# A change to a kernel

A Trainium2 kernel in raw Bass. Each change is traced through the code before it is run; then its result is given, and at the end why.

## The inputs

The reference program's inputs, by name, type and shape:

~~~text
x: float32 [8, 512, 512]
ctx_1024: float32 [8, 77, 512]
L0_xattn_Wq: float32 [512, 512]
L0_xattn_bq: float32 [512]
L0_xattn_Wk: float32 [512, 512]
L0_xattn_bk: float32 [512]
L0_xattn_Wv: float32 [512, 512]
L0_xattn_bv: float32 [512]
L0_xattn_Wo: float32 [512, 512]
L0_xattn_bo: float32 [512]
L0_ffn_ln1_weight: float32 [512]
L0_ffn_ln1_bias: float32 [512]
L0_ffn_ln2_weight: float32 [512]
L0_ffn_ln2_bias: float32 [512]
L0_ffn_qkv_weight: float32 [768, 512]
L0_ffn_proj_weight: float32 [512, 512]
L0_ffn_router_weight: float32 [512, 8]
L0_ffn_moe_w1: float32 [8, 512, 1024]
L0_ffn_moe_w2: float32 [8, 1024, 512]
~~~

## The kernel

This version passes the check below. Parts that the changes do not touch are left out, as marked.

~~~python
from contextlib import ExitStack
import concourse.bass as bass
from concourse import mybir
F32 = mybir.dt.float32
F32R = mybir.dt.float32r
I32 = mybir.dt.int32
F16 = mybir.dt.float16
ALU = mybir.AluOpType
ACT = mybir.ActivationFunctionType
X = mybir.AxisListType.X
P = 128
S = 8
L = 512
D = 512
KT = D // P
H = 16
DH = D // H
SK = 77
NKV = 4
# ... lines 20 to 22 left out
NT = S * NC
N = S * L
E = 8
# ... lines 26 to 29 left out
NBLK = E * BPE
GB = 2
GPE = BPE // GB
# ... lines 33 to 36 left out
TB = 32
FX = 7
# ... lines 39 to 66 left out
def need(engine, sem, value):
    if not isinstance(value, int) or value > 0:
        engine.wait_ge(sem, value)
def need_apart(engine, *waits):
    waits = [(sem, v if isinstance(v, int) else engine.to_reg(v)) for sem, v in waits]
    if not all(isinstance(v, int) for _, v in waits):
# ... lines 73 to 77 left out
def build(nc, a, out):
    x2d = a["x"].rearrange("b l d -> (b l) d")
# ... lines 80 to 83 left out
    with whole:
# ... lines 85 to 109 left out
        with main:
            build_main(nc, a, x2d, mid, out2d, z2d, small, logits, tops, choice, rows, weights, groups, keeper(main), sem)
# ... lines 112 to 114 left out
LP = 4
FF = LP + 10
STEPS = NT + FF + 6
EARLY_LOW = FF + 1
KEY_BANKS = (6, 7, 0, 1, 2, 3, 4, 5)
# ... lines 120 to 128 stand in the diff
    return i - lag if 0 <= i - lag < NT else None
# ... lines 130 to 142 stand in the diff
    return [job for job in jobs if job[1] is not None]
def own_bank(kind, t, j):
    if kind == "q":
# ... lines 146 to 152 stand in the diff
def psum_plan():
    place, ousted, user, turn = {}, {}, [None] * 8, [0, 3]
    def take(job, banks):
        place[job] = banks[0]
# ... lines 157 to 159 left out
    for n in range(8):
        take(("key", n, 0), [KEY_BANKS[n]])
# ... lines 162 to 165 left out
        for kind, t, j, half in psum_jobs(i):
# ... lines 167 to 174 left out
def build_main(nc, a, x2d, mid, out2d, z2d, small, logits, tops, choice, row_table, weights, groups, sb, sem):
    ident, ln1w, ln1b, ln2w, ln2b, bq, bk, mask, blocks, tmask = (
        small[n] for n in ("ident", "ln1w", "ln1b", "ln2w", "ln2b", "bq", "bk", "mask", "blocks", "tmask"))
    wr = small["wr"].rearrange("p (k e) -> p k e", e=E)
    wq = [sb("wq_hi", [P, KT, D], F32R), sb("wq_lo", [P, KT, D], F32R)]
    wo = [sb("wo_hi", [P, KT, D], F32R), sb("wo_lo", [P, KT, D], F32R)]
    kT = sb("kT", [P, KT, S * SK])
    va = sb("va", [SK, S, H, DH])
    bo = sb("bo", [P, D])
    xa = sb("xa", [P, 3, D])
    xc = sb("xc", [P, 2, D])
    xT = [sb("xT_hi", [P, KT, 2 * P], F32R), sb("xT_lo", [P, KT, 2 * P], F32R)]
    qT = sb("qT", [P, KT, 2 * P])
    pr = sb("pr", [P, 2, 4, 4, SK])
    pT = sb("pT", [SK, 4, 4, P])
# ... lines 190 to 195 stand in the diff
    expo = sb("expo", [P, 2])
    fx = sb("fx", [P, FX, D])
# ... lines 198 to 200 left out
    shared_space = sb("ctx_then_block", [P, KT * S * SK + KT * D])
# ... lines 202 to 211 left out
    cT = part(0, [KT, S * SK])
    rv = part(KT * S * SK, [KT, D])
# ... lines 214 to 216 left out
    hq, kbd = part(3072, [NKV, P]), part(3584, [NKV, 4, TB])
    vn = part(4096, [2, P])
    vbd = sb("vbd", [P, NKV, 4, DH])
    stage = fx[:, FX - 1, :]
    bv = vbd[:, :, :, :].rearrange("p g j d -> p (g j d)")
    rk = h1[:, :, 0:D]
    rpj = h1[:, :, 0:D]
    rq = fx[:, 0:4, :]
    rqkv = fx[:, 0:6, :].rearrange("p a d -> p (a d)").rearrange("p (k n) -> p k n", k=KT)
# ... lines 226 to 238 left out
    with main_psum:
        ps = main_psum.enter_context(nc.psum_tensor("main_ps", [P, 8, 512], F32))
        small_in, wv_in, wq_in, wo_in, qkv_in, pj_in, bias_in, tok_in = (
            sem(n) for n in ("small_in", "wv_in", "wq_in", "wo_in", "qkv_in", "pj_in", "bias_in", "tok_in"))
        keys_in = [sem(f"keys_in{k}") for k in range(KT)]
        xa_in = [sem(f"xa_in{n}") for n in range(3)]
        xc_in = [sem(f"xc_in{n}") for n in range(2)]
        fx_in = [sem(f"fx_in{n}") for n in range(FX)]
# ... lines 247 to 253 stand in the diff
                 "o2_mm ao_done a_hi a_lo pj_mm h0_done h1_done stat_h rstd_h z2_done base_done z2t_mm y2_done "
                 "lg_mm lg_evac cleared dve_link pool_link "
# ... lines 256 to 258 left out
        va_in = [sem(f"va_in{b}") for b in range(VB)]
        place, ousted = psum_plan()
        read_out = {
# ... lines 262 to 265 left out
            "s": lambda t, j: (s["shifted"], 2 * t + 2),
            "pv": lambda t, j: (s["o_lo"], t + 1), "z2t": lambda t, j: (s["y2_done"], 4 * t + 4),
            "pj": lambda t, j: (s["h1_done"], t + 1), "p2t": lambda t, j: (s["p2t_evac"], t + 1),
            "qkv": lambda t, j: (s["k_turned" if j else "q_turned"], t + 1),
            "lg": lambda t, j: (s["lg_evac"], t + 1), "wo": lambda t, j: (s["x2_done"], t + 1),
        }
        def bank(kind, t, j=0):
# ... lines 273 to 279 stand in the diff
            first = (f // 8) * P + (f % 8) * 16 + 4 * j
            return dram.rearrange("(s l) d -> s l d", l=L)[:, first:first + 4, :]
# ... lines 282 to 285 left out
        def split_matmuls(pe, dst, lhs, rhs):
            for k in range(KT):
                for n, (l, r) in enumerate(PASSES):
                    last = pe.matmul(dst, lhs(l, k), rhs(r, k), start=k == 0 and n == 0,
                                     stop=k == KT - 1 and n == 2)
            return last
        def parts(ap):
            return ap.rearrange("p (k n) -> p k n", k=KT)
        def value_rows(b):
            found = []
            for seq in range(S):
                first, end = max(seq * SK, P * b), min((seq + 1) * SK, P * (b + 1))
                if first < end:
                    found.append((seq, first - P * b, first - seq * SK, end - first))
            return found
        def weight_piece(i):
            n = i - 3
# ... lines 303 to 310 stand in the diff
        def _(sp):
            def load_x(t):
                need(sp, s["xt_mm"], t - 2)
                sp.dma_start(xa[:, t % 3, :], x2d[row0(t):row0(t) + P, :]).then_inc(xa_in[t % 3], 16)
            for k in range(KT):
                sp.dma_start(cT[:, k, :], a["ctx_columns"][:, k, :]).then_inc(keys_in[k], 16)
                sp.dma_start(rk[:, k, :], a["wk_rows"][:, k, :]).then_inc(keys_in[k], 16)
# ... lines 318 to 323 left out
            sp.dma_start(rv, a["wv_rows"]).then_inc(wv_in, 16)
            sp.dma_start(ro, a["wo_rows"]).then_inc(wo_in, 16)
            sp.wait_ge(s["wq_lo"], 1)
            sp.dma_start(rqkv, a["qkv_rows"]).then_inc(qkv_in, 16)
            sp.wait_ge(s["key_mm"], 8)
            sp.dma_start(rpj, a["proj_rows"]).then_inc(pj_in, 16)
# ... lines 330 to 345 stand in the diff
                    for j in range(4):
                        sp.dma_start(block_rows(z2d, f, j), h1[TB * j:TB * (j + 1), f % 4, :])\
# ... lines 348 to 355 left out
                if t is not None:
                    sp.wait_ge(s["x2_done"], t + 1)
                    sp.dma_start(mid[row0(t):row0(t) + P, :], x2[:, t % 2, :]).then_inc(x2_out[t % 2], 16)
# ... lines 359 to 381 left out
        def _(pool):
# ... lines 383 to 410 left out
            for i in range(STEPS):
# ... lines 412 to 428 left out
                if i == 2:
                    pool.wait_ge(s["wo_hi"], 1)
                    pool.tensor_tensor(wo[1][:, :, :], ro, wo[0][:, :, :].bitcast(F32), ALU.subtract)\
                        .then_inc(s["wo_lo"], 1)
                f = tile(i, FF)
                if f is not None:
                    pool.wait_ge(s["z_hi"], f + 1)
                    need(pool, s["qkv_mm"], 2 * (f - 1))
# ... lines 437 to 443 stand in the diff
                    shape = [P, NKV, 4, DH]
                    pool.tensor_tensor(vbd[:, :, :, :],
                                       bc(vn[:, f % 2, :].rearrange("p (g d) -> p g d", g=NKV), 2, shape),
                                       blocks.unsqueeze(1).unsqueeze(3).to_broadcast(shape), ALU.mult)\
                        .then_inc(s["v_spread"], 1)
                t = tile(i, LP)
                if t is not None:
                    pool.wait_ge(bias_in, 32)
                    pool.wait_ge(xc_in[t % 2], 16 * (t // 2 + 1))
                    pool.tensor_tensor(xc[:, t % 2, :], xc[:, t % 2, :], bo[:, :], ALU.add).then_inc(s["bias_x"], 1)
# ... lines 454 to 483 left out
                if piece is not None:
                    n, raw, halves, _ = piece
                    pool.wait_ge(s["piece_hi"], n + 1)
                    pool.tensor_tensor(halves[1], raw, halves[0].bitcast(F32), ALU.subtract).then_inc(s["piece_lo"], 1)
                if i == 11:
                    pool.wait_ge(s["val_mm"], VB)
                    pool.memset(kbd, 0.0).then_inc(s["cleared"], 1)
                if i == LATE:
                    pool.wait_ge(s["x2_done"], NT)
                    pool.memset(groups["xg"][:, :, :, :], 0.0).then_inc(s["xg_cleared"], 1)
                for j in FIRST_PIECES.get(i - 1, ()):
                    if j < 6:
                        weights["low"](pool, 0, 0, j)
            pool.wait_ge(s["xg_cleared"], 1)
        @block.scalar
        def _(act):
            def norm_x(t):
# ... lines 501 to 506 stand in the diff
            act.activation(wq[0][:, :, :], rq, ACT.Copy).then_inc(s["wq_hi"], 1)
            def exponentials(i):
                t = tile(i, 2)
                if t is not None:
                    for half in range(2):
# ... lines 512 to 517 stand in the diff
                    act.wait_ge(s["pv_mm"], t + 1)
                    need(act, s["wo_mm"], t)
                    act.activation(oT[0][:, :, :], parts(bank("pv", t)), ACT.Copy).then_inc(s["o_hi"], 1)
            act.dma_start(x2[0:TB, 0, 0:P], a["token_sel"]).then_inc(tok_in, 16)
            act.dma_start(x2[0:TB, 1, :], a["token_mask"]).then_inc(tok_in, 16)
# ... lines 523 to 534 stand in the diff
                    act.activation(token_mask[:, :], x2[0:TB, 1, :], ACT.Copy).then_inc(s["tok_done"], 1)
                    act.wait_ge(wo_in, 16)
                    act.activation(wo[0][:, :, :], ro, ACT.Copy).then_inc(s["wo_hi"], 1)
                t = tile(i, LP)
                if t is not None:
                    for j in range(4):
                        act.wait_ge(s["pt_mm"], 4 * t + j + 1)
                        need(act, s["pv_mm"], t)
# ... lines 543 to 548 stand in the diff
                if f is not None:
                    act.wait_ge(s["p2t_mm"], f + 1)
                    need(act, s["o2_mm"], f)
                    act.activation(p2T, parts(bank("p2t", f)), ACT.Copy).then_inc(s["p2t_evac"], 1)
                if i % 2 == 0 and tile(i, 2) is not None:
                    t = tile(i, 2)
                    act.wait_ge(small_in, 16)
                    for m in range(KT):
                        if m % 2 == 0:
                            act.wait_ge(s["q_mm"], t + m // 2 + 1)
# ... lines 559 to 562 left out
                if f is not None:
# ... lines 564 to 566 left out
                    for k in range(KT):
                        act.activation(y[:, k, :], bank("zt", f)[:, k * P:(k + 1) * P], ACT.Identity,
                                       bias=ln1b[:, k:k + 1], scale=ln1w[:, k:k + 1]).then_inc(s["y_done"], 1)
                    act.wait_ge(s["y_done"], 4 * f + 4)
                    need(act, s["qkv_mm"], 2 * (f - 1))
                    act.activation(zT[f % 2][0][:, :, :], y, ACT.Copy).then_inc(s["z_hi"], 1)
# ... lines 573 to 576 left out
                if f is not None:
# ... lines 578 to 580 left out
                    need(act, s["piece_lo"], 8)
                    act.activation(h1[:, f % 4, 0:D], fx[:, f % FX, :], ACT.Identity, bias=shift[:, f % 8:f % 8 + 1],
                                   scale=rf[:, f % 8, 1:2]).then_inc(s["h0_done"], 1)
                f = tile(i, FF + 2)
                if f is not None:
                    act.wait_ge(s["s2_sub"], f + 1)
                    act.activation(p2, p2, ACT.Exp, scale=SCALE).then_inc(s["exp2"], 1)
                f = tile(i, FF + 3)
                if f is not None:
                    act.wait_ge(s["ao_done"], f + 1)
                    need(act, s["pj_mm"], f)
                    act.activation(aT[0][:, :, :], parts(ao), ACT.Copy).then_inc(s["a_hi"], 1)
# ... lines 593 to 597 left out
                if f is not None:
                    act.wait_ge(s["lg_mm"], f + 1)
                    act.activation(logits[:, f, :], bank("lg", f)[:, 0:E], ACT.Copy).then_inc(s["lg_evac"], 1)
                f = tile(i, FF + 1)
# ... lines 602 to 608 stand in the diff
                f = tile(i, FF + 4)
                if f is not None:
                    act.wait_ge(s["z2t_mm"], f + 1)
                    need(act, s["lg_mm"], f)
                    for k in range(KT):
                        act.activation(y2[:, k, :], bank("z2t", f)[:, k * P:(k + 1) * P], ACT.Identity,
                                       bias=ln2b[:, k:k + 1], scale=ln2w[:, k:k + 1]).then_inc(s["y2_done"], 1)
# ... lines 616 to 636 left out
        def _(dve):
# ... lines 638 to 643 left out
            def stats_x(t):
                dve.wait_ge(xa_in[t % 3], 16 * (t // 3 + 1))
                need(dve, s["stat_x"], t)
                need(dve, s["rstd_x"], t - 1)
                stats(xa[:, t % 3, :], bnx, mvx[:, t % 2, :]).then_inc(s["stat_x"], 1)
# ... lines 649 to 651 left out
            def choose(a, b, third):
                shape = [P, b - a, E]
                ranked = bc(ranks, 1, shape)
                some = equal[:, 0:b - a, :]
                left = rest[:, a:b, :]
                def at_top(k, src):
                    return dve.tensor_tensor(some, src, tops[:, a:b, k:k + 1].to_broadcast(shape), ALU.is_equal)
                def lowest(k):
                    chained(dve.tensor_tensor(some, some, ranked, ALU.mult))
                    chained(dve.tensor_reduce(first[:, k, a:b], some, X, ALU.max))
                def mark(k):
                    return dve.tensor_tensor(hot[:, k, a:b, :], bc(first[:, k, a:b], 2, shape), ranked, ALU.is_equal)
                if third in (0, None):
                    dve.wait_ge(s["consts_done"], 1)
                    chained(at_top(0, logits[:, a:b, :]))
                    lowest(0)
                if third in (1, None):
                    chained(mark(0))
                    chained(dve.scalar_tensor_tensor(left, hot[:, 0, a:b, :], HUGE, logits[:, a:b, :], ALU.mult, ALU.add))
                    chained(at_top(1, left))
                if third in (2, None):
                    lowest(1)
                    chained(mark(1))
                    dve.tensor_tensor(choice["both"][:, a:b, :], hot[:, 0, a:b, :], hot[:, 1, a:b, :], ALU.add)\
                       .then_inc(s["counted"], 1)
# ... lines 677 to 719 left out
            def write_rows():
                table = ps[:, place["table", 0, 0], 0:NBLK]
                empty, negative, token = (choice[c] for c in ("empty", "negative", "token"))
                dve.wait_ge(s["tabled"], 2 * NT // BATCH)
                dve.tensor_scalar(negative, table, 0.0, N / 2.0 - 1, ALU.is_lt, ALU.add)
                chained(dve.tensor_scalar(empty, table, 0.0, 2.0 * N - (N / 2.0 - 1), ALU.is_equal, ALU.mult))
# ... lines 726 to 733 stand in the diff
            def take_keys(first, end):
                for n in range(first, end):
                    m, h = divmod(n, 2)
                    dve.wait_ge(s["key_mm"], n + 1)
                    dve.tensor_scalar(kT[:, m, h * HC:(h + 1) * HC], bank("key", n)[:, 0:HC], bk[:, m:m + 1], None,
                                      ALU.add).then_inc(s["key_done"], 1)
            def low_attended(i):
                t = tile(i, LP + 1)
                if t is not None:
                    dve.wait_ge(s["o_hi"], t + 1)
                    dve.tensor_tensor(oT[1][:, :, :], parts(bank("pv", t)), oT[0][:, :, :].bitcast(F32),
                                      ALU.subtract).then_inc(s["o_lo"], 1)
# ... lines 746 to 750 left out
                    dve.tensor_tensor(xT[1][:, :, half], parts(bank("xt", t)), xT[0][:, :, half].bitcast(F32),
                                      ALU.subtract).then_inc(s["xt_lo"], 1)
            take_keys(0, 6)
            def norm_z(i):
                f = tile(i, FF - 1)
                if f is not None:
                    dve.wait_ge(s["rstd_f"], f + 1)
                    dve.wait_ge(s["val_mm"], VB)
                    need(dve, s["zt_mm"], f)
                    dve.tensor_scalar(z, fx[:, f % FX, :], mvf[:, f % 2, 0:1], rf[:, f % 8, 0:1],
                                      ALU.subtract, ALU.mult).then_inc(s["z_done"], 1)
# ... lines 762 to 767 left out
            for i in range(STEPS):
                if i == 2:
                    take_keys(6, 8)
                if i == 0 or i > EARLY_LOW + 1:
# ... lines 772 to 782 stand in the diff
                    dve.wait_ge(s["pj_mm"], f + 1)
                    dve.tensor_tensor(h1[:, f % 4, 0:D], bank("pj", f), h1[:, f % 4, 0:D], ALU.add)\
# ... lines 785 to 788 left out
                if t is not None and i > EARLY_LOW:
                    stats_x(t)
                t = tile(i, LP + 1)
                if t is not None:
                    dve.wait_ge(s["wo_mm"], t + 1)
                    dve.wait_ge(s["bias_x"], t + 1)
                    dve.wait_ge(s["tok_done"], 1)
                    need(dve, x2_out[t % 2], 16 * (t // 2))
                    dve.tensor_tensor(x2[:, t % 2, :], bank("wo", t), xc[:, t % 2, :], ALU.add)\
                       .then_inc(s["x2_done"], 1)
# ... lines 799 to 801 left out
                if f is not None:
                    dve.wait_ge(s["s2_mm"], f + 1)
                    scores = bank("s2", f).rearrange("p (b k) -> p b k", b=16)
                    need(dve, s["p2t_mm"], f)
                    if i <= LATE:
# ... lines 807 to 809 left out
                f = tile(i, FF + 3)
                if f is not None:
# ... lines 812 to 819 stand in the diff
                        dve.wait_ge(va_in[b - 1], 16 * len(value_rows(b - 1)))
                    n = min(P, S * SK - P * b)
                    dve.tensor_tensor(stage[0:n, :], bank("val", b)[0:n, :], bv[0:n, :], ALU.add)\
                       .then_inc(s["val_done"], 1)
                t = tile(i, 2)
                if t is not None:
                    dve.wait_ge(s["s_mm"], t + 1)
                    dve.wait_ge(s["wo_lo"], 1)
# ... lines 828 to 834 left out
                if f is not None:
                    dve.wait_ge(s["a_hi"], f + 1)
                    dve.tensor_tensor(aT[1][:, :, :], parts(ao), aT[0][:, :, :].bitcast(F32),
                                      ALU.subtract).then_inc(s["a_lo"], 1)
                if t is not None:
                    need(dve, s["pt_mm"], 4 * (t - 1))
                    for half in range(2):
                        if i <= FF and half == (0 if t < S else 1):
                            sooner(i + 1)
                        dve.tensor_tensor(pr[:, t % 2, 2 * half:2 * half + 2, :, :],
                                          scores[:, 2 * half:2 * half + 2, :, :],
                                          bc(nm[:, 8 * half:8 * half + 8].rearrange("p (b g) -> p b g", b=2), 3,
                                             [P, 2, 4, SK]), ALU.add).then_inc(s["shifted"], 1)
                f = tile(i, FF + 4)
                if f is not None:
                    dve.wait_ge(s["rstd_h"], f + 1)
# ... lines 851 to 856 stand in the diff
                    need(dve, s["shared2"], f - 1)
                    chained(dve.tensor_reduce(den2[:, :], p2, X, ALU.add))
# ... lines 859 to 869 stand in the diff
                                               bank("qkv", f, 1)[rows, 0:P].rearrange("p (g d) -> p g d", g=NKV))
                    k_turn.then_inc(s["k_turned"], 1)
# ... lines 872 to 875 left out
                if f is not None:
                    dve.wait_ge(s["lg_evac"], f + 1)
                    chained(dve.max(tops[:, f, :], logits[:, f, :]))
                    need(dve, s["gap_exp"], f - 1)
# ... lines 880 to 885 stand in the diff
                    later(i + 1)
                t = tile(i, -1)
                if t is not None and 0 < i <= EARLY_LOW:
                    stats_x(t)
# ... lines 890 to 907 left out
        def _(pe):
            def transposes(kind, t, src):
                bank_free(pe, kind, t)
                for k in range(KT):
                    last = pe.transpose(bank(kind, t)[:, k * P:(k + 1) * P], src[:, k * P:(k + 1) * P], ident)
                return last
# ... lines 914 to 919 stand in the diff
                if a == 0:
                    bank_free(pe, "place", 0)
                pe.wait_ge(s["counted"], batches)
                for f in range(a, b):
# ... lines 924 to 926 left out
                        pe.matmul(places[:, f + 1:NT, :], same_seq, bc(both, 1, [P, NT - 1 - f, E]), start=False,
                                  stop=False)
# ... lines 929 to 945 stand in the diff
                if tp is not None:
                    for b in range(4):
                        pe.wait_ge(s["shared"], 2 * tp + b // 2 + 1)
                        bank_free(pe, "pt", tp, b)
                        for g in range(4):
                            last = pe.transpose(bank("pt", tp, b)[0:SK, g * P:(g + 1) * P], pr[:, tp % 2, b, g, :],
                                                ident)
                        last.then_inc(s["pt_mm"], 1)
# ... lines 954 to 959 stand in the diff
                    for j in range(2):
                        bank_free(pe, "q", tq, j)
                        for m in range(2):
                            cols = slice((2 * j + m) * P, (2 * j + m + 1) * P)
                            last = split_matmuls(pe, bank("q", tq, j)[:, m * 256:(m + 1) * 256],
                                                 lambda h, k: wq[h][:, k, cols], lambda h, k: xT[h][:, k, :])
                        last.then_inc(s["q_mm"], 1)
# ... lines 967 to 975 left out
                if fs is not None:
# ... lines 977 to 982 left out
                    for g in range(NKV):
                        last = pe.matmul(bank("s2", fs)[:, g * P:(g + 1) * P], hq[:, g, :],
                                         kbd[:, g, :, :].rearrange("p j k -> p (j k)"),
                                         start=i <= LATE, stop=i <= LATE or g == NKV - 1)
                    last.then_inc(s["s2_mm"], 1)
                if fo is not None:
                    pe.wait_ge(s["p2t_evac"], fo + 1)
                    pe.wait_ge(s["v_spread"], fo + 1)
                    bank_free(pe, "o2", fo)
                    for g in range(NKV):
                        last = pe.matmul(bank("o2", fo)[:, g * P:(g + 1) * P], p2T[:, g, :],
                                         vbd[:, g, :, :].rearrange("p j d -> p (j d)"), start=True, stop=True)
# ... lines 995 to 1009 stand in the diff
                    bank_free(pe, "s", tq)
                    for g in range(4):
                        for b in range(4):
                            rows = slice(b * DH, (b + 1) * DH)
                            last = pe.matmul(ps[:, b, g * SK:(g + 1) * SK],
                                             qT[rows, g, (tq % 2) * P:(tq % 2 + 1) * P],
                                             kT[rows, g, (tq % S) * SK:(tq % S + 1) * SK], start=True, stop=True)
                    last.then_inc(s["s_mm"], 1)
                if fq is not None:
                    pe.wait_ge(s["piece_lo"], 8)
# ... lines 1020 to 1023 left out
                for k in range(KT):
                    if fq is not None:
                        for n, (l, r) in enumerate(PASSES):
                            last = pe.matmul(bank("qkv", fq, 0), zT[fq % 2][l][:, k, :], wqkv[r][:, k, 0:D],
# ... lines 1028 to 1030 left out
                    if fr is not None:
                        pe.wait_ge(s["y2_done"], 4 * fr + k + 1)
                        last = pe.matmul(bank("lg", fr)[:, 0:E], y2[:, k, :], wr[:, k, :], start=k == 0,
# ... lines 1034 to 1043 left out
                if tp is not None:
# ... lines 1045 to 1049 left out
                    for g in range(4):
                        for b in range(4):
                            last = pe.matmul(bank("pv", tp)[b * DH:(b + 1) * DH, g * P:(g + 1) * P],
# ... lines 1053 to 1062 left out
            for b in range(2 * NT // BATCH):
                pe.wait_ge(s["hots"], b + 1)
                for n in range(BATCH):
                    last = pe.matmul(ps[:, place["table", 0, 0], 0:NBLK], choice["hot_row"][:, b % 2, :, n],
# ... lines 1067 to 1083 left out
CH = 8
PER = 2 * GPE
TURN = (2, 3, 1, 4, 0)
def table_col(g, b):
    e, turn = divmod(g.s, GPE)
    at = At(g.c, g.off - turn + TURN[turn], PER)
    return at.count(GB, b)
def expert_weights(a, sb, sem):
# ... lines 1092 to 1100 left out
    def weights_free(engine, c, p, j):
        if isinstance(c, int) and c == 0:
            return
        last = At(c, GPE * p - GPE - 1, PER)
# ... lines 1105 to 1125 left out
    def low(pool, c, p, j):
        n = At(c, CH * p + j, 2 * CH)
        pool.wait_ge(s["w_hi"], n.count(1, 1))
        weights_free(pool, c, p, j)
        pool.tensor_tensor(weight_piece(p, 1, j), raw[:, j % 2, :],
                           weight_piece(p, 0, j).bitcast(F32), ALU.subtract).then_inc(s["w_lo"], 1)
    return {"w1": w1, "w2": w2, "load": load, "high": high, "low": low, "counts": s}
def build_experts(nc, out2d, z2d, small, rows_table, weights, groups, sb, sem):
    ident, ln2w, ln2b = small["ident"], small["ln2w"], small["ln2b"]
    w1, w2, load, high, low = (weights[n] for n in ("w1", "w2", "load", "high", "low"))
# ... lines 1136 to 1139 left out
    xT = [[sb(f"gT_{p}{h}", [P, KT, GB * P], F32R) for h in range(2)] for p in range(2)]
# ... lines 1141 to 1143 left out
    W = GB * P
    with ExitStack() as st:
        pT = st.enter_context(nc.psum_tensor("gather_ps", [P, GB, 512], F32))
        pH = st.enter_context(nc.psum_tensor("hidden_ps", [P, 4, 512], F32))
        pY = st.enter_context(nc.psum_tensor("expert_ps", [P, GB, 512], F32))
# ... lines 1149 to 1167 left out
        def _(sp):
# ... lines 1169 to 1174 left out
        def weights_free(engine, c, p, j):
            if isinstance(c, int) and c == 0:
                return
            last = At(c, GPE * p - GPE - 1, PER)
# ... lines 1179 to 1182 left out
        def split_pieces(c, i):
# ... lines 1184 to 1186 left out
            at = (0, 2, 4, 6, 7, 8)
            return [(c, p, j) for j in range(at[g], at[g + 1])]
        @block.gpsimd
        def _(pool):
# ... lines 1191 to 1195 left out
            def step(c, i):
# ... lines 1197 to 1211 left out
                if g.within(NG):
                    need(pool, scattered[GB - 1], g.count(16))
                    for k in range(GB):
                        need_apart(pool, (s["summed"], g.count(GB, k + 1)))
# ... lines 1216 to 1221 stand in the diff
            for k in range(GB):
                pool.wait_ge(scattered[k], 16 * NG)
        @block.scalar
        def _(act):
# ... lines 1226 to 1245 left out
        def _(dve):
# ... lines 1247 to 1283 left out
        def _(pe):
            def turn_rows(c, i):
                g = At(c, i - 4, PER)
                if g.within(NG):
                    need(pe, s["yk_done"], g.count(KT))
                    for k in range(GB):
                        pe.wait_ge(gathered[g.s % 2][k], g.turns(2, 16, 16))
                        for m in range(KT):
                            last = pe.transpose(pT[:, k, m * P:(m + 1) * P], xg[:, g.s % 2, k, m * P:(m + 1) * P],
# ... lines 1293 to 1296 left out
            def step(c, i):
                g = At(c, i - 6, PER)
                if g.within(NG):
# ... lines 1300 to 1304 left out
                    with pe.If(row < N):
                        for q in range(4):
                            need(pe, s["gelu"], g.count(4, q - 3))
                            for f in range(2):
                                cols = slice((2 * q + f) * P, (2 * q + f + 1) * P)
                                for k in range(KT):
                                    if q == 0 and f == 0:
                                        pe.wait_ge(s["xt_lo"], g.count(KT, k + 1))
                                    for n, (l, r) in enumerate(PASSES):
                                        last = pe.matmul(pH[:, q, f * W:(f + 1) * W], w1[p][l][:, k, cols],
# ... lines 1315 to 1328 left out
                if g.within(NG):
# ... lines 1330 to 1335 left out
                    with pe.If(row < N):
                        for k in range(GB):
                            need(pe, s["summed"], g.count(GB, k - 1))
                            for f in range(FT):
                                for n, (l, r) in enumerate(PASSES):
                                    last = pe.matmul(pY[:, k, :], hT[par][l][:, f, k * P:(k + 1) * P],
# ... lines 1342 to 1352 left out
def constants(np):
# ... lines 1354 to 1357 left out
    place = block * 4 + pos
# ... lines 1359 to 1403 left out
~~~

## The check

Each version is built for the chip and then run in the instruction-level simulator with its race detector on. The run must end, and the outputs must be finite and agree with the reference within bounds. A version can fail by a data race, a semaphore race, a deadlock, NaN or inf, wrong values, a read of memory that it has not written, or a refusal by the build. The simulator fills memory that was never written with NaN and refuses most reads of bytes that still belong to an earlier tile.

## Change 1, to the kernel above

~~~diff
--- before.py
+++ after.py
@@ -120,9 +120,11 @@
 LATE = NT + LP + 2
 FIRST_PIECES = {LATE: (0,), LATE + 2: (1,), LATE + 4: (2,), LATE + 6: (3,), LATE + 7: (4,), LATE + 8: (5,),
                 LATE + 9: (6,), LATE + 10: (7,)}
-LATE_LOW = {LATE + 11: 6, LATE + 12: 7}
+LATE_LOW = {LATE + 11: 6}
 VB = -(-S * SK // P)
-CHOICES = {STEPS - 7: (0, 26, 0), STEPS - 6: (0, 26, 1), STEPS - 5: (0, 26, 2), STEPS - 2: (26, 31, None)}
+VALUES = {2: ((0, 0), (1, 2)), 3: ((2, 2),), 4: ((3, -1), (4, 2))}
+VALUE_BANKS = (4, 5, 4, 6, 5)
+CHOICES = {STEPS - 7: (0, 26, 0), STEPS - 6: (0, 26, 1), STEPS - 5: (0, 26, 2), STEPS - 3: (26, 31, None)}
 COUNTS = {STEPS - 4: (0, 9, 1), STEPS - 3: (9, 18, 1), STEPS - 2: (18, 26, 1), STEPS - 1: (26, 31, 2)}
 PASSES = ((0, 0), (0, 1), (1, 0))
 def tile(i, lag):
@@ -130,13 +132,15 @@
 def psum_jobs(i):
     tx, tq, tp, tw = tile(i, 1), tile(i, 2), tile(i, LP), tile(i, LP + 1)
     fz, fq, fs, fo, ft, fr = (tile(i, FF + n) for n in range(6))
-    jobs = [("xt", tx, 0, 1)] + [("pt", tp, j, 0) for j in range(4)] + [("p2t", fo, 0, 0)]
+    def values(stage):
+        return [("val", b, 0, 1) for b, at in VALUES.get(i, ()) if at == stage]
+    jobs = values(-1) + [("xt", tx, 0, 1)] + [("pt", tp, j, 0) for j in range(4)] + [("p2t", fo, 0, 0)]
+    jobs += values(0)
     if i % 2 == 0:
         jobs += [("q", tq, 0, 0), ("q", tq, 1, 0)]
     jobs += [("wo", tw, 0, 1), ("zt", fz, 0, 0)] if i == FF + 1 else [("zt", fz, 0, 0), ("wo", tw, 0, 1)]
     jobs += [("s2", fs, 0, 1), ("o2", fo, 0, 1)]
-    if 0 <= i - 2 < VB:
-        jobs += [("val", i - 2, 0, 1)]
+    jobs += values(2)
     jobs += [("s", tq, 0, 0), ("qkv", fq, 0, 1),
              ("lg", fr, 0, 1), ("qkv", fq, 1, 1)]
     jobs += [("z2t", ft, 0, 1), ("pv", tp, 0, 1), ("pj", fo, 0, 1)]
@@ -146,7 +150,9 @@
         return j
     if kind == "zt":
         return 2
-    if kind in ("pt", "val"):
+    if kind == "val":
+        return VALUE_BANKS[t]
+    if kind == "pt":
         return 4 + j % 2
     odd = {"xt": t, "pv": t + LP - 1, "wo": t + LP + 1}[kind] % 2
     return 6 + odd
@@ -190,6 +196,7 @@
     oT = [sb("oT_hi", [P, KT, P], F32R), sb("oT_lo", [P, KT, P], F32R)]
     x2 = sb("x2", [P, 2, D])
     wqkv = [sb("wqkv_hi", [P, KT, QKV], F32R), sb("wqkv_lo", [P, KT, QKV], F32R)]
+    cTh = [w[:, :, 0:S * SK] for w in wqkv]
     wpj = [sb("wpj_hi", [P, KT, D], F32R), sb("wpj_lo", [P, KT, D], F32R)]
     token_sel = sb("token_sel", [TB, P], F32R)
     token_mask = sb("token_mask", [TB, 16 * TB], F32R)
@@ -247,7 +254,7 @@
         x2_out = [sem(f"x2_out{n}") for n in range(2)]
         z2_out = [sem(f"z2_out{n}") for n in range(4)]
         base_out = [sem(f"base_out{n}") for n in range(FX)]
-        names = ("tok_done key_mm key_done val_mm val_done wq_hi wq_lo wo_hi wo_lo piece_hi piece_lo "
+        names = ("tok_done key_hi key_lo key_mm key_done val_mm val_done wq_hi wq_lo wo_hi wo_lo piece_hi piece_lo "
                  "stat_x rstd_x normed_x xt_mm xt_hi xt_lo q_mm q_evac s_mm shifted exp_done rec_done shared pt_mm "
                  "pt_evac pv_mm o_hi o_lo wo_mm bias_x x2_done stat_f rstd_f shift_f z_done zt_mm y_done z_hi z_lo "
                  "qkv_mm q_turned k_turned v_kept v_spread s2_mm s2_sub exp2 rec2_done shared2 p2t_mm p2t_evac "
@@ -273,7 +280,10 @@
             return ps[:, place[kind, t, j], :]
         def bank_free(pe, kind, t, j=0):
             for old, t_old, j_old in ousted[kind, t, j]:
-                pe.wait_ge(*read_out[old](t_old, j_old))
+                if old == "s" and kind != "s" and place[kind, t, j] < 2:
+                    pe.wait_ge(s["shifted"], 2 * t_old + 1)
+                else:
+                    pe.wait_ge(*read_out[old](t_old, j_old))
         def row0(t):
             return (t % S) * L + (t // S) * P
         def block_rows(dram, f, j):
@@ -303,8 +313,8 @@
             if not 0 <= n < 8:
                 return None
             if n < 4:
-                return n, rqkv[:, n, :], [w[:, n, :] for w in wqkv], qkv_in
-            return n, rpj[:, n - 4, :], [w[:, n - 4, :] for w in wpj], pj_in
+                return n, rpj[:, n, :], [w[:, n, :] for w in wpj], pj_in
+            return n, rqkv[:, n - 4, :], [w[:, n - 4, :] for w in wqkv], qkv_in
         HC = S * SK // 2
         block = main_psum.enter_context(nc.Block())
         @block.sync
@@ -330,16 +340,15 @@
             for i in range(STEPS):
                 if 0 < i < NT - 2:
                     load_x(i + 2)
-                b = i - 3
-                if 0 <= b < VB:
+                t = tile(i, LP)
+                if t is not None:
+                    need(sp, s["x2_done"], t - 1)
+                    sp.dma_start(xc[:, t % 2, :], x2d[row0(t):row0(t) + P, :]).then_inc(xc_in[t % 2], 16)
+                for b, _ in VALUES.get(i - 1, ()):
                     sp.wait_ge(s["val_done"], b + 1)
                     for seq, row, key, n in value_rows(b):
                         sp.dma_start(va[key:key + n, seq, :, :].rearrange("p h d -> p (h d)"), stage[row:row + n, :])\
                           .then_inc(va_in[b], 16)
-                t = tile(i, LP)
-                if t is not None:
-                    need(sp, s["x2_done"], t - 1)
-                    sp.dma_start(xc[:, t % 2, :], x2d[row0(t):row0(t) + P, :]).then_inc(xc_in[t % 2], 16)
                 f = tile(i, FF + 6)
                 if f is not None:
                     sp.wait_ge(s["weighed"], f + 1)
@@ -437,7 +446,7 @@
                     pool.tensor_tensor(zT[f % 2][1][:, :, :], y, zT[f % 2][0][:, :, :].bitcast(F32), ALU.subtract)\
                         .then_inc(s["z_lo"], 1)
                 f = tile(i, FF + 2)
-                if f is not None:
+                if f is not None and f + FF + 1 <= LATE:
                     pool.wait_ge(s["v_kept"], f + 1)
                     pool.wait_ge(s["val_done"], VB)
                     need(pool, s["o2_mm"], f)
@@ -501,6 +510,10 @@
                 act.wait_ge(s["rstd_x"], t + 1)
                 act.activation(xa[:, t % 3, :], xa[:, t % 3, :], ACT.Identity, bias=shift_x[:, t % 2:t % 2 + 1],
                                scale=rx[:, t % 2:t % 2 + 1]).then_inc(s["normed_x"], 1)
+            for k in range(KT):
+                act.wait_ge(keys_in[k], 32)
+                act.activation(cTh[0][:, k, :], cT[:, k, :], ACT.Copy)
+                act.activation(wpj[0][:, k, :], rk[:, k, :], ACT.Copy).then_inc(s["key_hi"], 1)
             for t in range(2):
                 norm_x(t)
             act.wait_ge(wq_in, 16)
@@ -512,6 +525,13 @@
                         act.wait_ge(s["shifted"], 2 * t + half + 1)
                         shares = pr[:, t % 2, 2 * half:2 * half + 2, :, :]
                         act.activation(shares, shares, ACT.Exp, scale=SCALE).then_inc(s["exp_done"], 1)
+            def normed_high(i):
+                t = tile(i, 1)
+                if t is not None:
+                    act.wait_ge(s["xt_mm"], t + 1)
+                    need(act, s["q_mm"], 2 * (t // 2))
+                    act.activation(xT[0][:, :, (t % 2) * P:(t % 2 + 1) * P], parts(bank("xt", t)), ACT.Copy)\
+                        .then_inc(s["xt_hi"], 1)
             def high_halves(i):
                 t = tile(i, LP)
                 if t is not None:
@@ -523,12 +543,9 @@
             act.dma_start(bv, a["L0_xattn_bv"].partition_broadcast(P)).then_inc(bias_in, 16)
             act.dma_start(bo[:, :], a["L0_xattn_bo"].partition_broadcast(P)).then_inc(bias_in, 16)
             for i in range(STEPS):
-                t = tile(i, 1)
-                if t is not None:
-                    act.wait_ge(s["xt_mm"], t + 1)
-                    need(act, s["q_mm"], 2 * (t // 2))
-                    act.activation(xT[0][:, :, (t % 2) * P:(t % 2 + 1) * P], parts(bank("xt", t)), ACT.Copy)\
-                        .then_inc(s["xt_hi"], 1)
+                turned_first = i % 2 == 1 and LP <= i <= FF
+                if not turned_first:
+                    normed_high(i)
                 if i == 2:
                     act.wait_ge(tok_in, 32)
                     act.activation(token_sel[:, :], x2[0:TB, 0, 0:P], ACT.Copy)
@@ -543,6 +560,8 @@
                         act.activation(pT[:, j, :, :],
                                        bank("pt", t, j)[0:SK, :].rearrange("p (g n) -> p g n", g=4),
                                        ACT.Copy).then_inc(s["pt_evac"], 1)
+                if turned_first:
+                    normed_high(i)
                 if 0 < i <= FF:
                     exponentials(i - 1)
                 f = tile(i, FF + 3)
@@ -602,7 +621,15 @@
                 if f is not None:
                     act.wait_ge(s["qkv_mm"], 2 * f + 2)
                     need(act, s["v_spread"], f - 1)
-                    act.activation(vn[:, f % 2, :], bank("qkv", f, 1)[:, P:2 * P], ACT.Copy).then_inc(s["v_kept"], 1)
+                    if i <= LATE:
+                        act.activation(vn[:, f % 2, :], bank("qkv", f, 1)[:, P:2 * P], ACT.Copy).then_inc(s["v_kept"], 1)
+                    else:
+                        act.wait_ge(s["v_spread"], f)
+                        need(act, s["o2_mm"], f)
+                        for b in range(4):
+                            last = act.activation(vbd[:, :, b, :], bank("qkv", f, 1)[:, P:2 * P]
+                                                  .rearrange("p (g d) -> p g d", g=NKV), ACT.Copy, scale=blocks[:, b:b + 1])
+                        last.then_inc(s["v_spread"], 1)
                 t = tile(i, 0)
                 if t is not None and i >= FF + 2:
                     norm_x(t)
@@ -726,8 +753,13 @@
                 chained(dve.tensor_tensor(token, table, empty, ALU.add))
                 chained(dve.tensor_tensor(token, token, negative, ALU.add))
                 chained(dve.tensor_copy(row_table[:, :], token))
-            for t in range(2):
-                stats_x(t)
+            for k in range(KT):
+                dve.wait_ge(s["key_hi"], k + 1)
+                dve.tensor_tensor(cTh[1][:, k, :], cT[:, k, :], cTh[0][:, k, :].bitcast(F32), ALU.subtract)
+                dve.tensor_tensor(wpj[1][:, k, :], rk[:, k, :], wpj[0][:, k, :].bitcast(F32), ALU.subtract)\
+                   .then_inc(s["key_lo"], 1)
+                if k % 2 == 1:
+                    stats_x(k // 2)
             dve.wait_ge(s["wq_hi"], 1)
             dve.tensor_tensor(wq[1][:, :, :], rq, wq[0][:, :, :].bitcast(F32), ALU.subtract).then_inc(s["wq_lo"], 1)
             dve.wait_ge(small_in, 16)
@@ -772,11 +804,11 @@
                     low_attended(i)
                     low_normed(i)
                 sooner, later = (low_attended, low_normed) if i % 2 == 0 else (low_normed, low_attended)
+                if i in CHOICES and i < STEPS - 3:
+                    choose(*CHOICES[i])
                 if i in LATE_LOW:
                     dve.wait_ge(weights["counts"]["w_lo"], LATE_LOW[i])
                     weights["low"](dve, 0, 0, LATE_LOW[i])
-                if i in CHOICES:
-                    choose(*CHOICES[i])
                 f = tile(i, FF + 4)
                 if f is not None:
                     dve.wait_ge(s["h0_done"], f + 1)
@@ -812,8 +844,7 @@
                     dve.wait_ge(s["o2_mm"], f + 1)
                     need(dve, s["a_lo"], f)
                     dve.transpose(ao, bank("o2", f)).then_inc(s["ao_done"], 1)
-                b = i - 2
-                if 0 <= b < VB:
+                for b, _ in VALUES.get(i, ()):
                     dve.wait_ge(s["val_mm"], b + 1)
                     dve.wait_ge(bias_in, 32)
                     if b > 0:
@@ -851,6 +882,12 @@
                     dve.wait_ge(s["base_done"], f + 1)
                     dve.tensor_scalar(h1[:, f % 4, 0:D], h1[:, f % 4, 0:D], mvh[:, f % 2, 0:1], rh[:, f % 2:f % 2 + 1],
                                       ALU.subtract, ALU.mult).then_inc(s["z2_done"], 1)
+                f = tile(i, FF + 1)
+                if f is not None:
+                    dve.wait_ge(s["qkv_mm"], 2 * f + 1)
+                    dve.wait_ge(s["cleared"], 1)
+                    need(dve, s["s2_mm"], f)
+                    dve.transpose(hq, parts(bank("qkv", f, 0))).then_inc(s["q_turned"], 1)
                 f = tile(i, FF + 2)
                 if f is not None:
                     dve.wait_ge(s["exp2"], f + 1)
@@ -859,11 +896,11 @@
                     dve.reciprocal(rec2[:, f % 2, :], den2[:, :]).then_inc(s["rec2_done"], 1)
                 f = tile(i, FF + 1)
                 if f is not None:
-                    dve.wait_ge(s["qkv_mm"], 2 * f + 1)
-                    dve.wait_ge(s["cleared"], 1)
-                    need(dve, s["s2_mm"], f)
-                    dve.transpose(hq, parts(bank("qkv", f, 0))).then_inc(s["q_turned"], 1)
-                    dve.wait_ge(s["v_kept"], f + 1)
+                    if i <= LATE:
+                        dve.wait_ge(s["v_kept"], f + 1)
+                    else:
+                        dve.wait_ge(s["v_spread"], f + 1)
+                        dve.wait_ge(s["qkv_mm"], 2 * f + 2)
                     for j in range(4):
                         rows = slice(TB * j, TB * (j + 1))
                         k_turn = dve.transpose(kbd[rows, :, j, :],
@@ -880,6 +917,8 @@
                     dve.tensor_tensor(gap[:, f % 2:f % 2 + 1], tops[:, f, 1:2], tops[:, f, 0:1], ALU.subtract).then_inc(s["gap"], 1)
                 if i <= LATE:
                     stats_f(i)
+                if i in CHOICES and i >= STEPS - 3:
+                    choose(*CHOICES[i])
                 if i <= FF:
                     if t is None:
                         sooner(i + 1)
@@ -914,6 +953,16 @@
             def turn_z(f):
                 pe.wait_ge(s["z_done"], f + 1)
                 transposes("zt", f, z).then_inc(s["zt_mm"], 1)
+            def values(i, stage):
+                for b, at in VALUES.get(i, ()):
+                    if at == stage:
+                        pe.wait_ge(wv_in, 16)
+                        bank_free(pe, "val", b)
+                        n = min(P, S * SK - P * b)
+                        for k in range(KT):
+                            last = pe.matmul(bank("val", b)[0:n, :], cT[:, k, P * b:P * b + n], rv[:, k, :],
+                                             start=k == 0, stop=k == KT - 1)
+                        last.then_inc(s["val_mm"], 1)
             def count_places(a, b, batches):
                 ahead, same_seq, lower_seq = (choice["orders"][:, m * P:(m + 1) * P] for m in range(3))
                 places = ps[:, place["place", 0, 0], 0:NT * E].rearrange("p (t e) -> p t e", e=E)
@@ -929,17 +978,22 @@
                     last = pe.matmul(places[:, f, :], ahead, both, start=False, stop=f == NT - 1)
                 return last
             for k in range(KT):
-                pe.wait_ge(keys_in[k], 32)
-                for n in range(8):
-                    m, h = divmod(n, 2)
-                    last = pe.matmul(bank("key", n)[:, 0:HC], rk[:, k, m * P:(m + 1) * P], cT[:, k, h * HC:(h + 1) * HC],
-                                     start=k == 0, stop=k == KT - 1)
-                    if k == KT - 1:
-                        last.then_inc(s["key_mm"], 1)
+                pe.wait_ge(s["key_hi"], k + 1)
+                for n_pass, (w, c) in enumerate(PASSES):
+                    if n_pass == 1:
+                        pe.wait_ge(s["key_lo"], k + 1)
+                    for n in range(8):
+                        m, h = divmod(n, 2)
+                        final = k == KT - 1 and n_pass == 2
+                        last = pe.matmul(bank("key", n)[:, 0:HC], wpj[w][:, k, m * P:(m + 1) * P],
+                                         cTh[c][:, k, h * HC:(h + 1) * HC], start=k == 0 and n_pass == 0, stop=final)
+                        if final:
+                            last.then_inc(s["key_mm"], 1)
             pe.wait_ge(small_in, 16)
             for i in range(STEPS):
                 tx, tq, tp, tw = tile(i, 1), tile(i, 2), tile(i, LP), tile(i, LP + 1)
                 fz, fq, fs, fo, ft, fr = (tile(i, FF + n) for n in range(6))
+                values(i, -1)
                 if tx is not None:
                     pe.wait_ge(s["normed_x"], tx + 1)
                     transposes("xt", tx, xa[:, tx % 3, :]).then_inc(s["xt_mm"], 1)
@@ -954,6 +1008,7 @@
                 if fo is not None:
                     pe.wait_ge(s["shared2"], fo + 1)
                     transposes("p2t", fo, p2.rearrange("p b k -> p (b k)")).then_inc(s["p2t_mm"], 1)
+                values(i, 0)
                 if i % 2 == 0 and tq is not None:
                     pe.wait_ge(s["xt_lo"], tq + 2)
                     pe.wait_ge(s["wq_lo"], 1)
@@ -995,15 +1050,7 @@
                     last.then_inc(s["o2_mm"], 1)
                 if i in COUNTS:
                     count_places(*COUNTS[i])
-                b = i - 2
-                if 0 <= b < VB:
-                    pe.wait_ge(wv_in, 16)
-                    bank_free(pe, "val", b)
-                    n = min(P, S * SK - P * b)
-                    for k in range(KT):
-                        last = pe.matmul(bank("val", b)[0:n, :], cT[:, k, P * b:P * b + n], rv[:, k, :],
-                                         start=k == 0, stop=k == KT - 1)
-                    last.then_inc(s["val_mm"], 1)
+                values(i, 2)
                 if tq is not None:
                     pe.wait_ge(s["q_evac"], 4 * (tq // 2) + 4)
                     pe.wait_ge(s["key_done"], 8)
@@ -1216,6 +1263,8 @@
                         pool.indirect_dma_start(out=out2d[:, :], out_offset=rows(g, k), in_=og[:, k, :],
                                                 in_offset=None, bounds_check=N - 1, oob_is_err=False,
                                                 compute_op=ALU.add).then_inc(scattered[k], 16)
+                if isinstance(c, int) and c == 0 and i == 5:
+                    low(pool, 0, 0, CH - 1)
                 for piece in split_pieces(c, i):
                     low(pool, *piece)
             pipeline(pool, step)
~~~

### Trace

1. Hunks in order.
- `LATE_LOW` loses piece 7. `VALUES` and `VALUE_BANKS` are new. The last `CHOICES` entry moves from STEPS-2 to STEPS-3.
- `psum_jobs` and `own_bank` re-place the "val" jobs (banks 4, 5, 4, 6, 5).
- `cTh` aliases `wqkv`; semaphores `key_hi` and `key_lo` are added.
- `bank_free` waits on half a score tile for banks 0 and 1.
- `weight_piece` swaps the wpj and wqkv order.
- SP: the xc load moves ahead of the value stores, which follow `VALUES.get(i - 1)`.
- Pool: spreading of v is limited to `f + FF + 1 <= LATE`.
- ACT: key high halves, `normed_high` placement, and a late branch that writes `vbd` and increments `v_spread`.
- DVE: key low halves, choice order, value loop, earlier `hq`, late wait on `v_spread`.
- PE: `values(i, stage)` and three-pass keys.
- Experts: pool does `low(pool, 0, 0, CH - 1)` at i == 5.

2. Constants. Tiles are P rows of L = 512 over S = 8, and with N = 4096 rows NT = 32. So LP = 4, FF = 14, STEPS = 52, LATE = 38, VB = ceil(616/128) = 5.

3. Keys. ACT waits `keys_in[k]` 32, writes `cTh[0]` and `wpj[0]`, then increments `key_hi`. DVE waits `key_hi` k+1, writes the low halves and increments `key_lo`. PE pass 0 waits `key_hi`; pass 1 waits `key_lo`. 616 columns fit the 768 of `wqkv` (`rqkv` is 6·512/4 = 768 wide). Could later weight pieces overwrite operands still being read? Piece 0 is now wpj behind `pj_in`, whose DMA follows `sp.wait_ge(s["key_mm"], 8)`. The wqkv pieces come later on the ACT queue, which the Trainium skill calls strict FIFO. This closes.

4. Could the `fx` rows be reloaded before the wqkv pieces, now last, are split? The wait on that load is left out. The last piece is i = 10 on Pool. Block 0 gathers rows of all eight sequences, so it needs the tiles through t = 7, whose `bias_x` is Pool step 11. No fault shows on the printed lines.

5. Value banks. At i = 2, b = 0 takes bank 4 after key 6 and b = 1 takes bank 5 after key 7; `take_keys(6, 8)` opens DVE step 2. At i = 3, b = 2 takes bank 4 after b = 0. At i = 4, b = 3 takes bank 6 after xt t = 2, which is lowered at the end of DVE step 2; b = 4 takes bank 5 after pt j = 3. The PE order (-1, xt, pt, p2t, 0, q … o2, 2, s) equals that of `psum_jobs`.

6. Can DVE step 4 stall on b = 4? It waits `va_in[3]`, stored in SP step 5 after `load_x(7)`, which needs `xt_mm` 5, the first transpose of PE step 5. That transpose takes bank 6 from b = 3 (`val_done` 4, already issued earlier in DVE step 4). PE step 4's pv for t = 0 needs keys 0–76, which are block 0; its exact wait is left out. The previous schedule stored blocks no earlier, so a wait it could satisfy is satisfied here. No cycle follows.

7. Half-tile release. `s` writes `ps[:, b, …]`, and half 0 reads `scores[:, 0:2]`, banks 0 and 1. The maxima in `nm` feed that instruction, so `shifted` 2t+1 follows every read of banks 0 and 1. Releasing them is sound, since the bank is the unit of collision.

8. Choices. The previous start-of-step-50 choice of 26..31 needed tops through f = 30 by step 49. The new one sits at the end of step 49, after `dve.max(tops[:, f, :], …)`. Piece 7's low half now increments `w_lo` from Pool; the `split_pieces` lines are partly left out, so nothing is claimed there. Moving `hq` ahead of `rec2` only waits on the qkv of PE's same step and on `cleared`; that qkv does not need this step's `rec2`.

9. Late v path, operands. `scale=blocks[:, b:b + 1]` is a [P, 1] fp32 scalar. Source `[P, 4, 32]` in PSUM and destination `vbd[:, :, b, :]` match. ScalarE may read PSUM. DVE reads the same bank only after `v_spread` f+1, so there is no collision.

10. Late v path, waits. The branch stands under `f = tile(i, FF + 1)` with `i > LATE`. First trip: i = 39, f = 24. Pool spreads f ≤ 23, so `act.wait_ge(s["v_spread"], f)` asks 24. Pool's f = 23 needs `o2_mm` 23, that is tile 22 in PE step 22 + 17 = 39, whose `p2t_evac` 23 ACT issued earlier in its own step 39. That wait can be met.

11. Next, `need(act, s["o2_mm"], f)` asks `o2_mm` ≥ 24, so o2 of tile 23 must finish. `fo` is `tile(i, FF + 3)`, so tile 23 is in PE step 40. Can it run while ACT sits in step 39? PE first executes `pe.wait_ge(s["p2t_evac"], fo + 1)`, i.e. 24. The increment is ACT's `act.activation(p2T, …).then_inc(s["p2t_evac"], 1)`, under the `f = tile(i, FF + 3)` that closes the exponentials lines. At ACT step 39 that f is 22, count 23. Count 24 comes in ACT step 40, behind the stalled wait in the same stream.

12. Does anything else raise either count? `o2_mm` is raised once per `fo` by PE, and `p2t_evac` once per f by ACT; each printed consumer counts in tiles. The former code had this same `o2_mm` wait on Pool at FF + 2, a different queue, while ACT wrote the double-buffered `vn[:, f % 2, :]` and needed only `v_spread` f-1. Moving the single-buffered `vbd` write into ACT one step earlier closes the loop: ACT(39) → o2 of tile 23 → `p2t_evac` 24 → ACT(40).

13. Forecast: the cycle depends on no timing, so every schedule should stop at step 39, with DVE also stuck on `v_spread` 25. The open points in steps 4, 6 and 8 are possible at most and none is shown. A deadlock is expected first.

Verdict before the run: it deadlocks (chance of passing: 4 in 100).

### Result

The version deadlocked.

~~~text
DeadlockException: Deadlock detected!
simulate(): machine quiescent with 20 timeline(s) still parked — deadlock:
  core 0 I-12976: parked on SemWait { wait: SyncWait { sync_type: semaphore, id: 180, ant_name: Some("z_done"), wait_mode: sem_ge_imm, wait_value: Some(27), wait_reg: None }, receive_overhead_ns: 12 }
  core 0 I-2092: parked on SemWait { wait: SyncWait { sync_type: semaphore, id: 218, ant_name: Some("gap_exp"), wait_mode: sem_ge_imm, wait_value: Some(21), wait_reg: None }, receive_overhead_ns: 35 }
  core 0 I-4171: parked on SemWait { wait: SyncWait { sync_type: semaphore, id: 197, ant_name: Some("o2_mm"), wait_mode: sem_ge_imm, wait_value: Some(24), wait_reg: None }, receive_overhead_ns: 8 }
[cut]
~~~

## Trying a fix

Step 11 found it: the parked `o2_mm` 24 is ACT's wait for f = 24. The `vbd` write must follow `p2t_evac` 24, yet `kbd` and the bank's release cannot wait that long. So v must leave PSUM through `vn` and be spread one step later, still on ACT.

~~~diff
--- before.py
+++ after.py
@@ -622,13 +622,14 @@
                     act.wait_ge(s["qkv_mm"], 2 * f + 2)
                     need(act, s["v_spread"], f - 1)
-                    if i <= LATE:
-                        act.activation(vn[:, f % 2, :], bank("qkv", f, 1)[:, P:2 * P], ACT.Copy).then_inc(s["v_kept"], 1)
-                    else:
-                        act.wait_ge(s["v_spread"], f)
-                        need(act, s["o2_mm"], f)
-                        for b in range(4):
-                            last = act.activation(vbd[:, :, b, :], bank("qkv", f, 1)[:, P:2 * P]
-                                                  .rearrange("p (g d) -> p g d", g=NKV), ACT.Copy, scale=blocks[:, b:b + 1])
-                        last.then_inc(s["v_spread"], 1)
+                    act.activation(vn[:, f % 2, :], bank("qkv", f, 1)[:, P:2 * P], ACT.Copy).then_inc(s["v_kept"], 1)
+                f = tile(i, FF + 2)
+                if f is not None and f + FF + 1 > LATE:
+                    act.wait_ge(s["v_kept"], f + 1)
+                    act.wait_ge(s["v_spread"], f)
+                    act.wait_ge(s["o2_mm"], f)
+                    for b in range(4):
+                        last = act.activation(vbd[:, :, b, :], vn[:, f % 2, :].rearrange("p (g d) -> p g d", g=NKV),
+                                              ACT.Copy, scale=blocks[:, b:b + 1])
+                    last.then_inc(s["v_spread"], 1)
                 t = tile(i, 0)
                 if t is not None and i >= FF + 2:
@@ -897,9 +898,5 @@
                 f = tile(i, FF + 1)
                 if f is not None:
-                    if i <= LATE:
-                        dve.wait_ge(s["v_kept"], f + 1)
-                    else:
-                        dve.wait_ge(s["v_spread"], f + 1)
-                        dve.wait_ge(s["qkv_mm"], 2 * f + 2)
+                    dve.wait_ge(s["v_kept"], f + 1)
                     for j in range(4):
                         rows = slice(TB * j, TB * (j + 1))
~~~

ACT first spreads f = 24 in step 40, after issuing `p2t_evac` 24, so `o2_mm` 24 can arrive; DVE turns k after `v_kept` alone. The waits order the reuse of `vn` and `vbd` and the handover of `v_spread` from Pool after count 24. No space is added. What the deadlock may have hidden remains: the ACT copy with a per-partition scale, the moved choice, and piece 7's low half on Pool. A pass is more likely than not. Chance of passing: 77 in 100.

The patched version passed the check.

The run confirms that the cycle is gone and that the copy with a per-partition scale passes in the simulator; no chip ran it. The fault is cured, ACT keeps the late spreading, and the direct PSUM-to-`vbd` write is given up. "v must leave PSUM through `vn`" is too strong: a second `vbd` buffer would also break the cycle, its space unchecked. "After `v_kept` alone" omits the `cleared` and `s2_mm` waits earlier in DVE's queue.

## Why change 1 failed

A wait in an in-order queue can be met only if no link of the chain behind it is issued later on that queue. Before the change Pool carried this wait, so ACT stayed free to issue the p2T copy, and two halves of `vn` let it run ahead of o2.

The rule comes from the code plus the Trainium skill's statement that ScalarE's queue is strict FIFO. A chip would hang too (not run): the semaphores and queue order are the program's own.

The trace in hindsight. The forecast was right, and steps 10 to 12 decided it. Recounted, their tile and step numbers hold, and the order of the p2T copy before the stalled branch in ACT's step is printed. Step 8 says that moving `hq` "only waits on the qkv of PE's same step and on `cleared`"; the printed lines also have `need(dve, s["s2_mm"], f)`, which PE meets before that qkv, so nothing rests on the omission. Step 13's "DVE also stuck on `v_spread` 25" is not in the printed part of the message. Steps 4, 6 and 8 rested partly on left-out lines; the patched version keeps the value, choice and piece hunks unchanged and passes, which settles those doubts for the simulator only.

To carry over. When work moves to another in-order queue or to an earlier step of a software pipeline, trace each wait it carries to the increment and check that no link of that chain is issued later on the same queue.
